# A change to a kernel

A Trainium2 kernel in Tile for eight cores. Each change is traced through the code before it is run; then its result is given, and at the end why.

## The inputs

From the reference program:

~~~python
kernel_name = 'mk_hybrid_d1_jaxref_r4_d2869d'
~~~

The reference program's inputs, by name, type and shape, before any split over the cores:

~~~text
L0_attn_a_x: bfloat16 [2, 1024, 512]
L0_attn_a_w_in: bfloat16 [2560, 512]
L0_attn_a_w_out: bfloat16 [512, 512]
L0_attn_b_Wq1: bfloat16 [512, 512]
L0_attn_b_Wq2: bfloat16 [512, 512]
L0_attn_b_Wk: bfloat16 [512, 512]
L0_attn_b_Wv: bfloat16 [512, 512]
L0_attn_b_Wlam: bfloat16 [512, 16]
L0_attn_b_Wo: bfloat16 [512, 512]
L0_ffn_w_gate_up: bfloat16 [4096, 512]
L0_ffn_w_proj: bfloat16 [512, 2048]
~~~

## The kernel

This version passes the check below. Parts that the changes do not touch are left out, as marked.

~~~python
import numpy as np
from concourse import mybir
import concourse.bass as bass
AF = mybir.ActivationFunctionType
ALU = mybir.AluOpType
AX = mybir.AxisListType
BF = mybir.dt.bfloat16
F32 = mybir.dt.float32
F16 = mybir.dt.float16
I32 = mybir.dt.int32
GROUPS = [list(range(8))]
RMS_EPS = 1.1920928955078125e-07
LN_EPS = 1e-5
NEG = -1.0e30
SCALE = 1.0 / float(np.sqrt(32.0))
def input_shard_spec():
    return {
        "L0_attn_a_x": ("core_a", ("core_b", "hbm"), None),
        "L0_attn_a_w_out": (("core_a", "core_b", "hbm"), None),
        "L0_ffn_w_gate_up": (("core_a", "core_b", "hbm"), None),
        "L0_ffn_w_proj": (None, ("core_a", "core_b", "hbm")),
    }
def bc(ap, shape):
    return ap.to_broadcast(shape)
class K:
    pass
def zipped(*gens):
    gens = list(gens)
    while gens:
        for g in list(gens):
            if next(g, 1) is not None:
                gens.remove(g)
# ... lines 33 to 56 left out
def layernorm(k, pool, src, xn, name):
    vec = k.nc.vector
    st = pool.tile([128, 6], F32, name=name + "_st")
    mv = pool.tile([128, 2], F32, name=name + "_mv")
    s = pool.tile([128, 4], F32, name=name + "_s")
    vec.bn_stats(st[:], src)
    yield
    vec.bn_aggr(mv[:], st[:])
    yield
    vec.tensor_single_scalar(s[:, 0:1], mv[:, 1:2], LN_EPS, ALU.add)
    yield
    yield from rsqrt(k, s[:, 0:1], s[:, 1:2], s[:, 2:3], s[:, 3:4])
    vec.tensor_scalar(xn, src, mv[:, 0:1], s[:, 1:2], ALU.subtract, ALU.mult)
    yield
def transpose_tokens(k, psp, xn, dst, copy, name):
    nc = k.nc
    tp = psp.tile([128, 4, 128], F16, name=name + "_tp", tag="tp")
    for c in range(4):
        nc.tensor.transpose(tp[:, c, :], xn[:, c * 128:(c + 1) * 128], k.identh[:])
    copy(dst, tp[:])
class Quant:
    def __init__(self, k, pool, w, ng, name):
        self.k, self.w, self.ng = k, w, ng
        self.s = pool.tile([128, ng], F32, name=name + "_s")
        self.sc = pool.tile([128, ng], BF, name=name + "_sc")
        self.thr = pool.tile([128, ng], F32, name=name + "_thr")
        self.A = pool.tile([128, ng, 64], BF, name=name + "_A")
        self.T = pool.tile([128, ng, 64], BF, name=name + "_T")
        self.S = pool.tile([128, ng, 64], BF, name=name + "_S")
    def scales(self):
        self.k.nc.vector.tensor_reduce(self.s[:], self.w, axis=AX.X, op=ALU.add, apply_absolute_value=True)
        yield
        yield from self.thresholds()
    def scales_scalar(self):
        for g in range(self.ng):
            self.k.nc.scalar.activation(self.A[:, g, :], self.w[:, g, :], AF.Abs, accum_out=self.s[:, g:g + 1])
    def thresholds(self):
        vec = self.k.nc.vector
        vec.tensor_scalar(self.sc[:], self.s[:], 1.0 / 64.0, 1e-8, ALU.mult, ALU.max)
        yield
        vec.tensor_single_scalar(self.thr[:], self.sc[:], 0.501953125, ALU.mult)
        yield
        vec.tensor_single_scalar(self.thr[:].bitcast(I32), self.thr[:].bitcast(I32), -65536, ALU.bitwise_and)
        yield
    def spread(self):
        pool = self.k.nc.gpsimd
        pool.tensor_copy(self.T[:], bc(self.thr[:].unsqueeze(2), [128, self.ng, 64]))
        pool.tensor_copy(self.S[:], bc(self.sc[:].unsqueeze(2), [128, self.ng, 64]))
    def words(self, ap):
        return ap.rearrange("p g f -> p (g f)").bitcast(I32)
    def magnitude(self):
        self.k.nc.vector.tensor_single_scalar(self.words(self.A[:]), self.words(self.w), 0x7FFF7FFF, ALU.bitwise_and)
    def compare(self):
        self.k.nc.vector.tensor_tensor(self.T[:], self.A[:], self.T[:], ALU.is_gt)
    def scale(self, eng):
        eng.tensor_mul(self.T[:], self.T[:], self.S[:])
    def sign(self):
        self.k.nc.vector.scalar_tensor_tensor(self.words(self.T[:]), self.words(self.w), -2147450880, self.words(self.T[:]), ALU.bitwise_and, ALU.bitwise_or)
def warm(k, psp, n):
    ps = psp.tile([128, 512], F32, name="warm_ps", tag="mm")
    for _ in range(n):
        k.nc.tensor.matmul(ps[:], k.ident[:], bc(k.zeros[:].unsqueeze(1), [128, 4, 128]), start=True, stop=True)
class FFN:
    def __init__(self, k, pool):
        self.k, self.pool, self.pend = k, pool, []
        self.xt = [pool.tile([128, 4, 128], F16, name=f"f_xt{t}") for t in range(2)]
        self.h = [[pool.tile([128, 2, 128], BF, name=f"f_h{i}_{t}") for t in range(2)] for i in range(8)]
        self.hs = [[pool.tile([128, 2, 128], BF, name=f"f_hs{i}_{t}") for t in range(2)] for i in range(8)]
        self.ms = pool.tile([128, 2, 4], F32, name="f_ms")
        self.tiles = [(i, 4 * (i % 4) + 2 * (i // 4) + hb, hb) for i in range(8) for hb in range(2)]
    def transpose(self, psp, xn, t, copy):
        transpose_tokens(self.k, psp, xn, self.xt[t][:], copy, f"f{t}")
    def square(self, keep=0):
        while len(self.pend) > keep:
            i, t = self.pend.pop(0)
            self.k.nc.scalar.activation(self.hs[i][t][:], self.h[i][t][:], AF.Square)
    def hidden(self, psp, i, t):
        k, nc = self.k, self.k.nc
        j, R = i // 4, i % 4
        ps = psp.tile([128, 4, 128], F32, name="f_gu", tag="mm")
        for gu in range(2):
            for hb in range(2):
                for c in range(4):
                    nc.tensor.matmul(ps[:, 2 * gu + hb, :], k.wg[j][:, R + 4 * gu, c, hb * 128:(hb + 1) * 128], self.xt[t][:, c, :], start=(c == 0), stop=(c == 3))
        th = self.pool.tile([128, 2, 128], BF, name="f_th", bufs=3)
        sg = self.pool.tile([128, 2, 128], BF, name="f_sg", bufs=3)
        nc.scalar.activation(th[:], ps[:, 0:2], AF.Tanh, scale=0.5)
        self.square(1)
        nc.vector.scalar_tensor_tensor(sg[:], th[:], 1.0, ps[:, 0:2], ALU.add, ALU.mult)
        nc.vector.tensor_mul(self.h[i][t][:], sg[:], ps[:, 2:4])
        self.pend.append((i, t))
    def project(self, psp, t, finish, split=False, mid=None):
        k, nc, ms = self.k, self.k.nc, self.ms[:, t]
        self.square()
        po = psp.tile([128, 512], F32, name="f_po", tag="mm")
        def part(c0, c1, n0, n1):
            for n, (i, w, hb) in list(enumerate(self.tiles))[n0:n1]:
                nc.tensor.matmul(po[:, c0:c1], self.h[i][t][:, hb, :], k.wp[:, w // 2, (w % 2) * 512 + c0:(w % 2) * 512 + c1], start=(n == 0), stop=(n == 15))
        part(0, 256 if split else 512, 0, 12)
        pss = psp.tile([128, 1], F32, name="f_ss", tag="tp")
        for n, (i, w, hb) in enumerate(self.tiles):
            nc.tensor.matmul(pss[:], self.hs[i][t][:, hb, :], k.onesc[:], start=(n == 0), stop=(n == 15))
        nc.vector.tensor_scalar(ms[:, 0:1], pss[:], 1.0 / 2048.0, 4.0 * RMS_EPS, ALU.mult, ALU.add)
        zipped(rsqrt(k, ms[:, 0:1], ms[:, 1:2], ms[:, 2:3], ms[:, 3:4]))
        if mid:
            mid()
        if split:
            part(0, 256, 12, 16)
            finish(po, ms[:, 1:2], 0, 256)
            po = psp.tile([128, 512], F32, name="f_po", tag="mm")
            part(256, 512, 0, 16)
            finish(po, ms[:, 1:2], 256, 512)
        else:
            part(0, 512, 12, 16)
            finish(po, ms[:, 1:2], 0, 512)
SHIFT_FIRST, SHIFT = 0.0, 40.0
def attention_units():
    def piece(kt, pq, off):
        r0 = (kt + 1 - pq) // 2
        return (kt, r0, off, (4 - r0) * 128)
    def expand(us, b, pq):
        return [(b, pq, pr, [piece(kt, pq, off) for kt, off in u]) for u in us for pr in range(2)]
    early = [[(0, 0)], [(2, 0), (6, 384)], [(4, 0)]]
    late = {0: [[(1, 0), (5, 384)], [(3, 0)]], 1: [[(0, 0)], [(1, 0)], [(2, 0), (6, 384)], [(3, 0), (7, 384)], [(4, 0), (5, 256)]]}
    first = [expand(early, b, 0) for b in range(2)] + [expand(late[0], b, 0) for b in range(2)]
    second = [[u for u in expand(late[1], b, 1) if u[2] == pr] for b in range(2) for pr in range(2)]
    return sum(first, []), sum(second, [])
class Attention:
    def __init__(self, k, sp, psp, q_r, k_r, v_r, y_s, bufs):
        self.k, self.sp, self.psp, self.q, self.kk, self.v, self.y, self.bufs = k, sp, psp, q_r, k_r, v_r, y_s, bufs
        first, second = attention_units()
        self.units = first + second
        self.half = len(first)
        self.st, self.P, self.acc, self.part = {}, {}, {}, {}
        self.rall = sp.tile([128, 2, 2, 2, 4, 2], F32, name="rall")
        self.bad = sp.tile([128, 2, 32], BF, name="bad")
        self.flag = sp.tile([1, 2], I32, name="flag")
        order = []
        for b in range(2):
            for early in (True, False):
                for pr in range(2):
                    order += [u for u in range(self.half) if self.units[u][0] == b and self.units[u][2] == pr and (self.units[u][3][0][0] % 2 == 0) == early]
        self.todo = order + list(range(self.half, len(self.units)))
        self.left = {}
        for u in self.todo:
            g = self.units[u][:3]
            self.left[g] = self.left.get(g, 0) + 1
    def scores(self, u):
        if u >= len(self.units):
            return
        nc, k = self.k.nc, self.k
        b, pq, pr, pieces = self.units[u]
        s = self.st[u] = self.psp.tile([128, 2, 512], F32, name="st", tag="st", bufs=2)
        diag = [off // 128 for kt, r0, off, n in pieces if kt % 2 == pq]
        for x, (kt, r0, off, n) in enumerate(pieces):
            for i in range(2):
                p0 = 32 * (2 * pr + i)
                nc.tensor.matmul(s[:, i, off:off + n].rearrange("p (r f) -> p r f", f=128), self.kk[p0:p0 + 32, 4 * b + kt // 2, (kt % 2) * 128:(kt % 2) * 128 + 128], self.q[p0:p0 + 32, 4 * b + r0:4 * b + 4, pq * 128:pq * 128 + 128], start=(x == 0), stop=(x == len(pieces) - 1 and not diag), tile_position=(p0, 0))
        if diag:
            step = diag[-1] - diag[0] or 1
            for i in range(2):
                nc.tensor.matmul(s[:, i, :].rearrange("p (a f) -> p a f", f=128)[:, diag[0]:diag[-1] + 1:step, :], k.ident[:], bc(k.maskT[:].unsqueeze(1), [128, len(diag), 128]), start=False, stop=True)
    def probs(self, u):
        nc, k = self.k.nc, self.k
        b, pq, pr, pieces = self.units[u]
        s, n, o = self.st.pop(u), sum(x[3] for x in pieces), 0
        p = self.P[u] = self.bufs[u] if u < len(self.bufs) else self.sp.tile([128, 2, 512], BF, name="P", tag="P", bufs=4)[:]
        if pq == 0 and pieces[0][0] == 0:
            nc.scalar.activation(p[:, :, 0:128], s[:, :, 0:128], AF.Exp, scale=SCALE, bias=-SHIFT_FIRST)
            o = 128
        nc.scalar.activation(p[:, :, o:n], s[:, :, o:n], AF.Exp, scale=SCALE, bias=k.nshift[:])
    def values(self, last, count):
        nc = self.k.nc
        while self.todo and self.todo[0] <= last and count:
            u = self.todo.pop(0)
            count -= 1
            b, pq, pr, pieces = self.units[u]
            g = (b, pq, pr)
            start = g not in self.acc
            if start:
                self.acc[g] = self.psp.tile([128, 4, 2, 33], F32, name="acc", tag="acc", bufs=2)
            a, p = self.acc[g], self.P.pop(u)
            self.left[g] -= 1
            for x, (kt, r0, off, n) in enumerate(pieces):
                c = (2 * (kt % 2) + pr) * 33
                for R in range(r0, 4):
                    for i in range(2):
                        o = off + (R - r0) * 128
                        nc.tensor.matmul(a[:, R, i, :], p[:, i, o:o + 128], self.v[:, 4 * b + kt // 2, c:c + 33], start=(start and x == 0 and R == r0 and i == 0), stop=(not self.left[g] and x == len(pieces) - 1 and R == 3 and i == 1))
            if not self.left[g]:
                self.combine(b, pq, pr)
    def combine(self, b, pq, pr):
        vec, sp, a = self.k.nc.vector, self.sp, self.acc[b, pq, pr]
        ra = self.rall[:, pq, b, pr]
        vec.reciprocal(ra, a[:, :, :, 32])
        y = sp.tile([128, 4, 2, 32], F32, name=f"yp{pr}", tag=f"yp{pr}", bufs=2)
        if pr == 0:
            vec.tensor_mul(y[:], a[:, :, :, 0:32], bc(ra.unsqueeze(3), [128, 4, 2, 32]))
            self.part[b, pq] = y
            return
        r = sp.tile([128, 4, 2], F32, name="r", tag="r", bufs=2)
        vec.tensor_mul(r[:], ra, self.v[:, 4 * b:4 * b + 4, 132 + 2 * pq:134 + 2 * pq])
        vec.tensor_mul(y[:], a[:, :, :, 0:32], bc(r[:].unsqueeze(3), [128, 4, 2, 32]))
        vec.tensor_sub(self.y[pq][:, 4 * b:4 * b + 4, :], self.part[b, pq][:].rearrange("p r i f -> p r (i f)"), y[:].rearrange("p r i f -> p r (i f)"))
    def check(self, pq):
        vec = self.k.nc.vector
        rv = self.rall[:, pq].rearrange("p b q r i -> p (b q r i)")
        vec.tensor_single_scalar(self.bad[:, 0], rv, 1e32, ALU.is_gt)
        vec.scalar_tensor_tensor(self.bad[:, 1], rv, 1e-35, self.bad[:, 0], ALU.is_lt, ALU.add)
    def count(self, pq, pf):
        k = self.k
        k.nc.tensor.matmul(pf, k.onesc[:], self.bad[:, 1], start=True, stop=True)
        k.nc.vector.tensor_reduce(self.flag[:, pq:pq + 1], pf, axis=AX.X, op=ALU.max)
def attention_true_max(k, tc, sp, big, score_tiles, pt, acc, q_r, k_r, v_r, y, pq):
    nc = k.nc
    qb = sp.tile([128, 1024], F16, name="qb")
    kb = sp.tile([128, 1024], F16, name="kb")
    vb = sp.tile([128, 4, 132], BF, name="vb")
    lb = sp.tile([128, 4, 2], BF, name="lb")
    yb = sp.tile([128, 4, 64], BF, name="yb")
    wide, p, ps = big[:, 0:1920], big[:, 2048:3072], big[:, 3072:4096]
    nc.gpsimd.memset(wide, 0.0)
    nc.gpsimd.affine_select(out=wide, in_=wide, pattern=[[-1, 1920]], compare_op=ALU.is_ge, fill=NEG, base=896, channel_multiplier=1)
    with tc.For_i(0, 2, name="batch") as b:
# ... lines 281 to 284 left out
        with tc.For_i(0, 4, name="tile") as t:
            qt = sp.tile([128, 128], F16, name="qt")
            mask = sp.tile([128, 1024], BF, name="mask")
            nc.vector.tensor_copy(qt[:], qb[:, bass.ds(t * 256 + pq * 128, 128)])
            nc.vector.tensor_copy(mask[:], wide[:, bass.ds(896 - pq * 128 - t * 256, 1024)])
            ss = sp.tile([128, 1024], F32, name="ss")
            nm = sp.tile([128, 1], F32, name="nm")
# ... lines 292 to 305 left out
            r = sp.tile([128, 4], F32, name="r")
            nc.vector.reciprocal(r[:], acc[:, :, 32])
            nc.vector.tensor_mul(r[:, 2:4].unsqueeze(1), r[:, 2:4].unsqueeze(1), lb[:, bass.ds(t, 1), :])
            yn = sp.tile([128, 4, 32], F32, name="yn")
            nc.vector.tensor_mul(yn[:], acc[:, :, 0:32], bc(r[:].unsqueeze(2), [128, 4, 32]))
            yt = sp.tile([128, 64], BF, name="yt")
# ... lines 312 to 314 left out
def kernel(tc, ins, outs):
# ... lines 316 to 322 left out
    with tc.sbuf_pool(name="const", bufs=1) as cp:
        ident = cp.tile([128, 128], BF, name="ident")
        identh = cp.tile([128, 128], F16, name="identh")
        maskT = cp.tile([128, 128], BF, name="maskT")
        ones = cp.tile([128, 128], BF, name="ones")
        zeros = cp.tile([128, 128], BF, name="zeros")
        half = cp.tile([128, 1], F32, name="half")
        nshift = cp.tile([128, 1], F32, name="nshift")
        k.onesc = cp.tile([128, 1], BF, name="onesc")
        selw = cp.tile([128, 28], BF, name="selw")
        selT = cp.tile([16, 512], BF, name="selT")
        k.ident, k.identh, k.zeros, k.maskT, k.nshift = ident, identh, zeros, maskT, nshift
        k.wg = [cp.tile([128, 8, 4, 256], BF, name=f"wg{j}") for j in range(2)]
        k.wp = cp.tile([128, 8, 1024], BF, name="wp")
        x2 = [cp.tile([128, 512], F32, name=f"x2_{t}") for t in range(2)]
        x3 = [cp.tile([128, 512], F32, name=f"x3_{t}") for t in range(2)]
        wpr = cp.tile([128, 4, 256], BF, name="wpr")
        Qp = Quant(k, cp, wpr[:].rearrange("p c (g f) -> p (c g) f", f=64), 16, "qp")
        wqn = cp.tile([128, 2, 4, 512], BF, name="wqn")
        wkn = cp.tile([128, 4, 512], BF, name="wkn")
        pT = cp.tile([128, 2, 512], BF, name="pT")
        xt0 = [cp.tile([128, 512], BF, name=f"xt0_{t}") for t in range(2)]
        fp = cp
        if True:
# ... lines 347 to 352 left out
            class PS:
                @staticmethod
                def tile(shape, dt, name, tag):
                    return psp.tile(shape, dt, name=name, tag=tag, bufs=2 if tag == "tp" else 6)
            wir = {y: sp.tile([64, 512], BF, name=f"wir{y}") for y in (3,)}
            wirr = sp.tile([64, 5, 512], BF, name="wirr")
            wor = sp.tile([64, 512], BF, name="wor")
            wgr = cp.tile([128, 4, 512], BF, name="wgr")
            order = (3, 1, 2, 0, 4, 5)
            winS = {y: sp.tile([128, 4, 64], BF, name=f"winS{y}") for y in order}
            winG = {y: sp.tile([128, 8, 4, 64], BF, name=f"winG{y}") for y in order}
            def fl(t):
                return t[:].rearrange("p c f -> p (c f)")
# ... lines 366 to 374 left out
            first = sp.tile([128, 1], F32, name="first")
# ... lines 376 to 378 left out
            pool.tensor_copy(identh[:], ident[:])
            pool.memset(half[:], 0.5)
            pool.memset(nshift[:], -SHIFT)
            pool.memset(zeros[:], 0.0)
            d1 = [sp.tile([128, 8, 64], F32, name=f"d1_{i}") for i in range(2)]
            pool.affine_select(out=selw[:], in_=ones[:, 0:28], pattern=[[-32, 28]], compare_op=ALU.is_ge, fill=0.0, base=12 * 32, channel_multiplier=1)
            pool.affine_select(out=selw[:], in_=selw[:], pattern=[[32, 28]], compare_op=ALU.is_ge, fill=0.0, base=31 - 12 * 32, channel_multiplier=-1)
            pool.memset(selT[:], 1.0)
# ... lines 387 to 390 left out
            def send(y):
                n_ = order.index(y)
                src = wor[:] if y == 5 else wir[3][:] if y == 3 else wirr[:, y, :]
                tp = PS.tile([128, 4, 64], BF, name="wtp", tag="tp")
                for kk in range(4):
                    pe.transpose(tp[:, kk, :], src[:, kk * 128:(kk + 1) * 128], ident[0:64, 0:64])
                act.copy(winS[y][:], tp[:])
                inc = cc_.remote_dma_broadcast_einops(winG[y][:].rearrange("p r c f -> p r (c f)"), winS[y][:].rearrange("p c f -> p (c f)"), remote_sem=cc_.sems[n_], repeat="R p f -> S p R f")
                cc_.wait_inc(cc_.sems[n_], inc, acquire=[winG[y][:]])
# ... lines 400 to 405 left out
            xn = [sp.tile([128, 512], F16, name=f"l0_xn{t}") for t in range(2)]
            xnT = sp.tile([128, 4, 256], F16, name="l0_xt")
# ... lines 408 to 410 left out
            def proj(y):
                ph = []
                for hf in range(2):
                    ps = PS.tile([128, 2, 256], F32, name=f"pj{y}", tag="mm")
                    ph.append(ps)
                    for c in range(2):
                        for kk in range(4):
                            for h in range(2):
                                pe.matmul(ps[64 * h:64 * h + 64, c, :], winG[y][:, 2 * (2 * hf + c) + h, kk, :], xnT[:, kk, :], start=(kk == 0), stop=(kk == 3), tile_position=(0, 64 * h))
                return ph
# ... lines 421 to 424 left out
            def fill0():
                Qg[0].magnitude()
                yield
                Qg[1].magnitude()
                yield
                Qg[0].compare()
                yield
# ... lines 432 to 434 left out
            def halves(shape, dt, name):
                return [sp.tile(shape, dt, name=f"{name}{i}") for i in range(2)]
# ... lines 437 to 439 left out
            L = halves([128, 8, 64], F32, "L")
# ... lines 441 to 464 left out
            cs = sp.tile([128, 32], F32, name="cs")
# ... lines 466 to 472 left out
            pm = PS.tile([128, 2, 16], F32, name="pm", tag="tp")
# ... lines 474 to 476 left out
            mq = sp.tile([128, 32], F32, name="mq")
            rq = halves([128, 32], F32, "rq")
            rw = sp.tile([128, 32], F32, name="rw")
            rqb = sp.tile([128, 32], BF, name="rqb")
            def state(i):
                vec.tensor_mul(kt[i][:], kt[i][:], v[i][:])
                yield
                vec.tensor_mul(wgt[i][:], kt[i][:], wgt[i][:])
                yield
                vec.tensor_tensor_scan(fl(L[i]), fl(a[i]), wgt[i][:], 0.0, ALU.mult, ALU.add)
                yield
                vec.tensor_copy(cs[:, 8 * i:8 * i + 8], pre[i][:, :, 63])
                vec.tensor_copy(cs[:, 16 + 8 * i:24 + 8 * i], L[i][:, :, 63])
                yield
            def rms():
                vec.tensor_scalar(mq[:], pm[:].rearrange("p t h -> p (t h)"), 1.0 / 32.0, RMS_EPS, ALU.mult, ALU.add)
                yield
                yield from rsqrt(k, mq[:], rq[0][:], rq[1][:], rw[:])
                vec.tensor_copy(rqb[:], rq[0][:])
                yield
            zipped(state(0))
            zipped(state(1))
            ev = sp.tile([128, 8, 32], F32, name="ev")
# ... lines 500 to 514 left out
            dP = sp.tile([128, 4, 33], F32, name="dP")
            dL = sp.tile([128, 4, 33], F32, name="dL")
            E = sp.tile([128, 4, 33], F32, name="E")
            evv = ev[:].rearrange("p r (z c h) -> p z c r h", z=2, c=4)
            cin = sp.tile([128, 4, 4], F32, name="cin")
# ... lines 520 to 542 left out
            gT = [cp.tile([128, 4, 256], BF, name=f"gT{j}") for j in range(2)]
            def gather(j, between=None):
                qv = Qg[j].T[:].rearrange("p (c g) f -> p c (g f)", c=2)
                tp = PS.tile([128, 4, 256], BF, name="gtp", tag="tp")
                for cc in range(2):
                    for kk in range(4):
                        pe.transpose(tp[:, kk, cc * 128:(cc + 1) * 128], qv[:, cc, kk * 128:(kk + 1) * 128], ident[:])
                if between:
                    between()
                act.copy(gT[j][:], tp[:])
                inc = cc_.remote_dma_broadcast_einops(k.wg[j][:].rearrange("p r c f -> p r (c f)"), gT[j][:].rearrange("p c f -> p (c f)"), remote_sem=cc_.sems[j], repeat="R p f -> S p R f")
                cc_.wait_inc(cc_.sems[j], inc, acquire=[k.wg[j][:]])
            M = halves([128, 8, 64], F32, "M")
# ... lines 556 to 561 left out
            rqT = sp.tile([16, 256], BF, name="rqT")
            prt = PS.tile([16, 256], BF, name="prt", tag="tp")
            pb = [PS.tile([128, 2, 256], F32, name=f"pb{i}", tag="mm") for i in range(2)]
            def spread_rms():
                warm(k, PS, 3)
                for tt in range(2):
                    pe.transpose(prt[:, tt * 128:(tt + 1) * 128], rqb[:, tt * 16:(tt + 1) * 16], ident[:])
                act.copy(rqT[:], prt[:])
# ... lines 570 to 574 left out
            po = [PS.tile([128, 512], F32, name=f"po1_{t}", tag="mm") for t in range(2)]
            def outproj(y, start, stop, tts=(0, 1), cs=range(4)):
                for tt in tts:
                    for c in cs:
                        pe.matmul(po[tt][:], y(c, tt), winG[5][:, :, c, :], start=(start and c == 0), stop=(stop and c == 3))
# ... lines 580 to 588 left out
            def pre1(tt):
                if tt == 1:
                    Qg[1].sign()
                vec.tensor_add(x2[tt][:], po[tt][:], xt0[tt][:])
                return x2[tt]
            Qp.scales_scalar()
            f_xn = [fp.tile([128, 512], F16, name=f"f_xn{t}") for t in range(2)]
# ... lines 596 to 601 left out
            wq = ap.tile([128, 4, 8, 128], BF, name="wq")
            wk = ap.tile([128, 4, 8, 4, 32], BF, name="wk")
            q_s = [ap.tile([128, 8, 128], F16, name=f"q_s{t}") for t in range(2)]
            k_s = [ap.tile([128, 8, 128], F16, name=f"k_s{t}") for t in range(2)]
            v_s = ap.tile([128, 8, 136], BF, name="v_s")
            q_r = ap.tile([128, 8, 256], F16, name="q_r")
            k_r = ap.tile([128, 8, 256], F16, name="k_r")
            v_r = ap.tile([128, 8, 136], BF, name="v_r")
            y_s = [ap.tile([128, 8, 64], BF, name=f"y_s{t}") for t in range(2)]
            y_r = [ap.tile([128, 8, 64], BF, name=f"y_r{t}") for t in range(2)]
            wv = ap.tile([128, 4, 512], BF, name="wv")
            wo = ap.tile([128, 4, 512], BF, name="wo")
            wl = ap.tile([128, 4, 16], BF, name="wl")
            mark = ap.tile([1, 16], BF, name="mark")
            def load_weights():
                nc.sync.dma_start(out=wv[:], in_=ins["L0_attn_b_Wv"].rearrange("(c p) d -> p c d", p=128))
                nc.sync.dma_start(out=wl[:], in_=ins["L0_attn_b_Wlam"].rearrange("(c p) d -> p c d", p=128))
                nc.sync.dma_start(out=wo[:], in_=ins["L0_attn_b_Wo"].rearrange("(c p) d -> p c d", p=128))
                pool.memset(v_s[:, :, 0:132].rearrange("p s (a f) -> p s a f", f=33)[:, :, :, 32:33], 1.0)
            def gather_b():
                gather(1)
                cf.__exit__(None, None, None)
            for i in range(4):
                pool.tensor_copy(wk[:, :, :, i, :], wkn[:, :, (i // 2) * 256:(i // 2) * 256 + 256].rearrange("p c (s f) -> p c s f", s=8))
            def quant_b():
                Qp.compare()
                Qp.scale(pool)
                for i in range(2):
                    pool.tensor_copy(wq[:, :, :, i * 64:(i + 1) * 64], wqn[:, i].rearrange("p c (s f) -> p c s f", s=8))
            def quant_c():
                Qp.sign()
            def quant_d():
                qpv = Qp.T[:].rearrange("p (c g) f -> p c (g f)", c=4)
                tp = PS.tile([128, 2, 512], BF, name="ptp", tag="tp")
# ... lines 636 to 646 left out
                pool.affine_select(out=maskT[:], in_=zeros[:], pattern=[[1, 128]], compare_op=ALU.is_ge, fill=NEG, base=0, channel_multiplier=-1)
            xn2 = [fp.tile([128, 512], F16, name=f"l2_xn{t}") for t in range(2)]
            xb = [fp.tile([128, 4, 128], F16, name=f"l2_xt{t}") for t in range(2)]
            def finish1(tt):
                def finish(po, r, c0, c1):
                    vec.scalar_tensor_tensor(x3[tt][:], po[:], r, x2[tt][:], ALU.mult, ALU.add)
                    zipped(layernorm(k, fp, x3[tt][:], xn2[tt][:], f"l2_{tt}"))
                return finish
# ... lines 655 to 659 left out
            for j in (0, 4):
                for t in range(2):
                    for i in range(4):
                        f1.hidden(PS, i + j, t)
                        if (i + j, t) in hooks:
                            hooks[i + j, t]()
            f1.project(PS, 0, finish1(0))
            f1.project(PS, 1, finish1(1), mid=lambda: transpose_tokens(k, PS, xn2[0], xb[0][:], act.copy, "l20"))
            p1.__exit__(None, None, None)
            v_sv = v_s[:, :, 0:132].rearrange("p s (t h f) -> p s t h f", t=2, h=2)
            v_sl = v_s[:, :, 132:136].rearrange("p s (t h) -> p s t h", t=2)
            tl = fp.tile([128, 2, 16], F32, name="tl")
# ... lines 672 to 674 left out
            s3 = tc.sbuf_pool(name="s3", bufs=1)
            sp = s3.__enter__()
            p2 = tc.psum_pool(name="ps2", bufs=1)
            psp2 = p2.__enter__()
            class PS2:
                @staticmethod
                def tile(shape, dt, name, tag):
                    return psp2.tile(shape, dt, name=name, tag="mm", bufs=2)
            def two(t):
                return t[:].rearrange("p (i g) f -> p i (g f)", i=2)
            early = [wqn[:, i, 2 * j:2 * j + 2] for i in range(2) for j in range(2)] + [w[:, 2 * j:2 * j + 2] for w in (wkn, wgr) for j in range(2)]
            early += [two(t) for t in (Qp.A, Qp.S, Qg[1].A, Qg[1].S)]
            at = Attention(k, sp, psp2, q_r, k_r, v_r, y_s, early)
            def project_qk(tt, w, s, hf):
                ps = PS2.tile([128, 4, 128], F32, name="pqk", tag="mm")
                for i in range(4):
                    for c in range(4):
                        pe.matmul(ps[:, i, :], w[:, c, hf * 4 + i, :], xb[tt][:, c, :], start=(c == 0), stop=(c == 3))
                (act.copy if tt == 0 else vec.tensor_copy)(s[tt][:, hf * 4:hf * 4 + 4, :], ps[:])
            def exchange(n_, tt, s, d):
                inc = cc_.remote_dma_broadcast_einops(d[:, :, tt * 128:(tt + 1) * 128], s[tt][:], remote_sem=cc_.sems[2 * n_ + tt], rearrange="R p S f -> S p R f")
                cc_.wait_inc(cc_.sems[2 * n_ + tt], inc, acquire=[d[:, :, tt * 128:(tt + 1) * 128]])
            def project_v(tt):
                pl = PS2.tile([128, 16], F32, name="pl", tag="mm")
                for c in range(4):
                    pe.matmul(pl[:], xb[tt][:, c, :], wl[:, c, :], start=(c == 0), stop=(c == 3))
                pv = PS2.tile([128, 512], F32, name="pv2", tag="mm")
                for c in range(4):
                    pe.matmul(pv[:], xb[tt][:, c, :], wv[:, c, :], start=(c == 0), stop=(c == 3))
                act.activation(tl[:, tt, :], pl[:], AF.Tanh, scale=0.5)
                for hf in range(2):
                    (act.copy if hf == 0 and tt == 0 else vec.tensor_copy)(v_sv[:, :, tt, hf, 0:32], pv[:, hf * 256:hf * 256 + 256].rearrange("p (s f) -> p s f", s=8))
                vec.tensor_scalar(v_sl[:, :, tt, :], tl[:, tt, :].rearrange("p (s h) -> p s h", s=8), 0.5, 0.5, ALU.mult, ALU.add)
# ... lines 708 to 711 left out
            transpose_tokens(k, PS2, xn2[1], xb[1][:], act.copy, "l21")
            project_v(0)
            project_qk(1, wkv, k_s, 0)
# ... lines 715 to 719 left out
            at.probs(0)
            at.scores(2)
            project_qk(1, wq[:], q_s, 1)
            exchange(1, 1, q_s, q_r)
            at.probs(1)
            at.scores(3)
            project_v(1)
            inc = cc_.remote_dma_broadcast_einops(v_r[:], v_s[:], remote_sem=cc_.sems[4], rearrange="R p S f -> S p R f")
            cc_.wait_inc(cc_.sems[4], inc, acquire=[v_r[:]])
            ca.__exit__(None, None, None)
            f2 = FFN(k, ap)
            x5 = [sp.tile([128, 512], BF, name=f"x5_{t}") for t in range(2)]
            yT2 = [sp.tile([128, 4, 128], BF, name=f"yT2_{t}") for t in range(2)]
            po3 = {}
            def correct(tt, score_tiles, pt, acc):
                sched.__exit__(None, None, None)
                nbad = nc.values_load(at.flag[0:1, tt:tt + 1], min_val=0, max_val=128)
                with tc.If(nbad > 0):
                    with tc.sbuf_pool(name=f"s3b{tt}", bufs=1) as sp2:
                        attention_true_max(k, tc, sp2, wqn[:].rearrange("p a c f -> p (a c f)"), score_tiles(), pt(), acc(), q_r, k_r, v_r, y_s[tt], tt)
                return tc.manual_schedule()
            def send_y(tt):
                with tc.collective(replica_groups=GROUPS, shared_outs=[y_r[tt][:]], sems=1, stream="a") as cc_:
                    inc = cc_.remote_dma_broadcast_einops(y_r[tt][:], y_s[tt][:], remote_sem=cc_.sems[0], rearrange="R p S f -> S p R f")
                    cc_.wait_inc(cc_.sems[0], inc, acquire=[y_r[tt][:]])
            def turn_y(psp, tt, copy):
                yf = y_r[tt][:].rearrange("p r f -> p (r f)")
                tp = psp.tile([128, 4, 128], BF, name="ytp", tag="tp")
                for c in range(4):
                    pe.transpose(tp[:, c, :], yf[:, c * 128:(c + 1) * 128], ident[:])
                copy(yT2[tt][:], tp[:])
            def outproj_y(psp, tt):
                po = psp.tile([128, 512], F32, name="po3", tag="mm")
                for c in range(4):
                    pe.matmul(po[:], yT2[tt][:, c, :], wo[:, c, :], start=(c == 0), stop=(c == 3))
                vec.tensor_add(x2[tt][:], po[:], x3[tt][:])
                zipped(layernorm(k, fp, x2[tt][:], f_xn[tt][:], f"f_ln{tt}"))
            N, H = len(at.units), at.half
            for u in range(2, N):
                at.probs(u)
                if u == H + 3:
                    at.count(0, PS2.tile([1, 32], F32, name="pf", tag="mm")[:])
                if u == H + 5:
                    st2 = lambda: psp2.tile([128, 2, 512], F32, name="st", tag="st", bufs=2)
                    sched = correct(0, lambda: [(lambda t: [t[:, i] for i in range(2)])(st2())][0], lambda: PS2.tile([128, 1024], BF, name="fpt", tag="mm")[:], lambda: psp2.tile([128, 4, 33], F32, name="facc", tag="acc", bufs=2))
                    sched.__enter__()
                    send_y(0)
                at.scores(u + 2)
                if u >= 6:
                    at.values(u - 1, 2)
                if u == H + 1:
                    at.check(0)
                if u == H + 8:
                    turn_y(PS2, 0, vec.tensor_copy)
                if u == H + 9:
                    outproj_y(PS2, 0)
                if u == H + 14:
                    f2.transpose(PS2, f_xn[0], 0, vec.tensor_copy)
            at.values(N, N)
            at.check(1)
            p2.__exit__(None, None, None)
            p4 = tc.psum_pool(name="ps4", bufs=1)
            psp = p4.__enter__()
            for i in range(2):
                f2.hidden(PS, i, 0)
            at.count(1, PS.tile([1, 32], F32, name="pf", tag="tp")[:])
            f2.hidden(PS, 2, 0)
            one = lambda: PS.tile([128, 512], F32, name="fst", tag="mm")[:]
            sched = correct(1, lambda: [one(), one()], lambda: PS.tile([128, 1024], BF, name="fpt", tag="tp")[:], lambda: PS.tile([128, 4, 33], F32, name="facc", tag="mm"))
            sched.__enter__()
            send_y(1)
            for i in range(3, 8):
                f2.hidden(PS, i, 0)
                if i == 5:
                    turn_y(PS, 1, act.copy)
            outproj_y(PS, 1)
            pieces = ((0, 0, 512), (1, 0, 256), (1, 256, 512))
            wk_ = wk[:].rearrange("p c s a f -> p (c s a f)")
            every = [wq[:].rearrange("p c s f -> p (c s f)").rearrange("p (r f) -> p r f", r=8)]
# ... lines 799 to 801 left out
            ov = out.rearrange("b t d -> (b t) d").rearrange("(r t p) d -> t p r d", t=2, p=128)
            def finish2(tt):
                def finish(po, r, c0, c1):
                    n_ = pieces.index((tt, c0, c1))
                    vec.scalar_tensor_tensor(x5[tt][:, c0:c1], po[:, c0:c1], r, x2[tt][:, c0:c1], ALU.mult, ALU.add)
                    inc = cc_.remote_dma_broadcast_einops(every[n_], x5[tt][:, c0:c1], remote_sem=cc_.sems[n_], repeat="R p f -> S p R f")
                    cc_.wait_inc(cc_.sems[n_], inc, acquire=[every[n_]])
                return finish
            f2.project(PS, 0, finish2(0))
            f2.transpose(PS, f_xn[1], 1, act.copy)
# ... lines 812 to 822 left out
~~~

## The check

Each version is built for the chip and then run in the instruction-level simulator with its race detector on. The run must end, and the outputs must be finite and agree with the reference within bounds. A version can fail by a data race, a semaphore race, a deadlock, NaN or inf, wrong values, a read of memory that it has not written, or a refusal by the build. The simulator fills memory that was never written with NaN and refuses most reads of bytes that still belong to an earlier tile. Tile gives a tile its slot at its first write; tiles of one tag take their slots in the order in which the code first writes them, while other ready work may be reordered; a deadlock over slots is found when the kernel is built.

## Change 1, to the kernel above

~~~diff
--- before.py
+++ after.py
@@ -170,15 +170,16 @@
             part(0, 512, 12, 16)
             finish(po, ms[:, 1:2], 0, 512)
 SHIFT_FIRST, SHIFT = 0.0, 40.0
+LIFT = (SHIFT - SHIFT_FIRST) / SCALE
 def attention_units():
     def piece(kt, pq, off):
         r0 = (kt + 1 - pq) // 2
         return (kt, r0, off, (4 - r0) * 128)
     def expand(us, b, pq):
         return [(b, pq, pr, [piece(kt, pq, off) for kt, off in u]) for u in us for pr in range(2)]
-    early = [[(0, 0)], [(2, 0), (6, 384)], [(4, 0)]]
-    late = {0: [[(1, 0), (5, 384)], [(3, 0)]], 1: [[(0, 0)], [(1, 0)], [(2, 0), (6, 384)], [(3, 0), (7, 384)], [(4, 0), (5, 256)]]}
-    first = [expand(early, b, 0) for b in range(2)] + [expand(late[0], b, 0) for b in range(2)]
+    early = [[(0, 0)], [(2, 0), (6, 384)]]
+    late = {0: [[(1, 0), (5, 384)], [(4, 0), (3, 256)]], 1: [[(0, 0)], [(1, 0)], [(2, 0), (6, 384)], [(3, 0), (7, 384)], [(4, 0), (5, 256)]]}
+    first = [expand(us, b, 0) for us, b in ((early, 0), (early[:1], 1), (late[0], 0), (early[1:], 1), (late[0], 1))]
     second = [[u for u in expand(late[1], b, 1) if u[2] == pr] for b in range(2) for pr in range(2)]
     return sum(first, []), sum(second, [])
 class Attention:
@@ -191,12 +192,8 @@
         self.rall = sp.tile([128, 2, 2, 2, 4, 2], F32, name="rall")
         self.bad = sp.tile([128, 2, 32], BF, name="bad")
         self.flag = sp.tile([1, 2], I32, name="flag")
-        order = []
-        for b in range(2):
-            for early in (True, False):
-                for pr in range(2):
-                    order += [u for u in range(self.half) if self.units[u][0] == b and self.units[u][2] == pr and (self.units[u][3][0][0] % 2 == 0) == early]
-        self.todo = order + list(range(self.half, len(self.units)))
+        self.todo = [u for b in range(2) for pr in range(2) for u in range(self.half) if self.units[u][0] == b and self.units[u][2] == pr]
+        self.todo += range(self.half, len(self.units))
         self.left = {}
         for u in self.todo:
             g = self.units[u][:3]
@@ -206,25 +203,26 @@
             return
         nc, k = self.k.nc, self.k
         b, pq, pr, pieces = self.units[u]
-        s = self.st[u] = self.psp.tile([128, 2, 512], F32, name="st", tag="st", bufs=2)
-        diag = [off // 128 for kt, r0, off, n in pieces if kt % 2 == pq]
+        first = pq == 0 and pieces[0][0] == 0
+        s = self.st[u] = self.psp.tile([128, 2, 512], F32, name="st", tag="st", bufs=3)
         for x, (kt, r0, off, n) in enumerate(pieces):
             for i in range(2):
                 p0 = 32 * (2 * pr + i)
-                nc.tensor.matmul(s[:, i, off:off + n].rearrange("p (r f) -> p r f", f=128), self.kk[p0:p0 + 32, 4 * b + kt // 2, (kt % 2) * 128:(kt % 2) * 128 + 128], self.q[p0:p0 + 32, 4 * b + r0:4 * b + 4, pq * 128:pq * 128 + 128], start=(x == 0), stop=(x == len(pieces) - 1 and not diag), tile_position=(p0, 0))
-        if diag:
-            step = diag[-1] - diag[0] or 1
-            for i in range(2):
-                nc.tensor.matmul(s[:, i, :].rearrange("p (a f) -> p a f", f=128)[:, diag[0]:diag[-1] + 1:step, :], k.ident[:], bc(k.maskT[:].unsqueeze(1), [128, len(diag), 128]), start=False, stop=True)
+                nc.tensor.matmul(s[:, i, off:off + n].rearrange("p (r f) -> p r f", f=128), self.kk[p0:p0 + 32, 4 * b + kt // 2, (kt % 2) * 128:(kt % 2) * 128 + 128], self.q[p0:p0 + 32, 4 * b + r0:4 * b + 4, pq * 128:pq * 128 + 128], start=(x == 0), stop=(x == len(pieces) - 1 and not first), tile_position=(p0, 0))
+        if first:
+            for i in range(2):
+                nc.tensor.matmul(s[:, i, 0:128], k.ident[:], k.lift[:], start=False, stop=True)
     def probs(self, u):
         nc, k = self.k.nc, self.k
         b, pq, pr, pieces = self.units[u]
-        s, n, o = self.st.pop(u), sum(x[3] for x in pieces), 0
-        p = self.P[u] = self.bufs[u] if u < len(self.bufs) else self.sp.tile([128, 2, 512], BF, name="P", tag="P", bufs=4)[:]
-        if pq == 0 and pieces[0][0] == 0:
-            nc.scalar.activation(p[:, :, 0:128], s[:, :, 0:128], AF.Exp, scale=SCALE, bias=-SHIFT_FIRST)
-            o = 128
-        nc.scalar.activation(p[:, :, o:n], s[:, :, o:n], AF.Exp, scale=SCALE, bias=k.nshift[:])
+        s, n = self.st.pop(u), sum(x[3] for x in pieces)
+        p = self.P[u] = self.bufs.pop(0) if self.bufs else self.sp.tile([128, 2, 512], BF, name="P", tag="P", bufs=6)[:]
+        nc.scalar.activation(p[:, :, 0:n], s[:, :, 0:n], AF.Exp, scale=SCALE, bias=k.nshift[:])
+        diag = [off // 128 for kt, r0, off, n in pieces if kt % 2 == pq]
+        if diag:
+            step = diag[-1] - diag[0] or 1
+            d = p.rearrange("p i (a f) -> p i a f", f=128)[:, :, diag[0]:diag[-1] + 1:step, :]
+            nc.gpsimd.affine_select(out=d, in_=d, pattern=[[0, 2], [0, len(diag)], [1, 128]], compare_op=ALU.is_ge, fill=0.0, base=0, channel_multiplier=-1)
     def values(self, last, count):
         nc = self.k.nc
         while self.todo and self.todo[0] <= last and count:
@@ -234,7 +232,7 @@
             g = (b, pq, pr)
             start = g not in self.acc
             if start:
-                self.acc[g] = self.psp.tile([128, 4, 2, 33], F32, name="acc", tag="acc", bufs=2)
+                self.acc[g] = self.psp.tile([128, 4, 2, 33], F32, name="acc", tag="acc", bufs=1)
             a, p = self.acc[g], self.P.pop(u)
             self.left[g] -= 1
             for x, (kt, r0, off, n) in enumerate(pieces):
@@ -245,6 +243,7 @@
                         nc.tensor.matmul(a[:, R, i, :], p[:, i, o:o + 128], self.v[:, 4 * b + kt // 2, c:c + 33], start=(start and x == 0 and R == r0 and i == 0), stop=(not self.left[g] and x == len(pieces) - 1 and R == 3 and i == 1))
             if not self.left[g]:
                 self.combine(b, pq, pr)
+                return
     def combine(self, b, pq, pr):
         vec, sp, a = self.k.nc.vector, self.sp, self.acc[b, pq, pr]
         ra = self.rall[:, pq, b, pr]
@@ -258,6 +257,8 @@
         vec.tensor_mul(r[:], ra, self.v[:, 4 * b:4 * b + 4, 132 + 2 * pq:134 + 2 * pq])
         vec.tensor_mul(y[:], a[:, :, :, 0:32], bc(r[:].unsqueeze(3), [128, 4, 2, 32]))
         vec.tensor_sub(self.y[pq][:, 4 * b:4 * b + 4, :], self.part[b, pq][:].rearrange("p r i f -> p r (i f)"), y[:].rearrange("p r i f -> p r (i f)"))
+    def done(self, pq):
+        return not any(self.units[u][1] == pq for u in self.todo)
     def check(self, pq):
         vec = self.k.nc.vector
         rv = self.rall[:, pq].rearrange("p b q r i -> p (b q r i)")
@@ -323,15 +324,15 @@
     with tc.sbuf_pool(name="const", bufs=1) as cp:
         ident = cp.tile([128, 128], BF, name="ident")
         identh = cp.tile([128, 128], F16, name="identh")
-        maskT = cp.tile([128, 128], BF, name="maskT")
         ones = cp.tile([128, 128], BF, name="ones")
         zeros = cp.tile([128, 128], BF, name="zeros")
         half = cp.tile([128, 1], F32, name="half")
         nshift = cp.tile([128, 1], F32, name="nshift")
+        lift = cp.tile([128, 128], BF, name="lift")
         k.onesc = cp.tile([128, 1], BF, name="onesc")
         selw = cp.tile([128, 28], BF, name="selw")
         selT = cp.tile([16, 512], BF, name="selT")
-        k.ident, k.identh, k.zeros, k.maskT, k.nshift = ident, identh, zeros, maskT, nshift
+        k.ident, k.identh, k.zeros, k.nshift, k.lift = ident, identh, zeros, nshift, lift
         k.wg = [cp.tile([128, 8, 4, 256], BF, name=f"wg{j}") for j in range(2)]
         k.wp = cp.tile([128, 8, 1024], BF, name="wp")
         x2 = [cp.tile([128, 512], F32, name=f"x2_{t}") for t in range(2)]
@@ -379,6 +380,7 @@
             pool.tensor_copy(identh[:], ident[:])
             pool.memset(half[:], 0.5)
             pool.memset(nshift[:], -SHIFT)
+            pool.memset(lift[:], LIFT)
             pool.memset(zeros[:], 0.0)
             d1 = [sp.tile([128, 8, 64], F32, name=f"d1_{i}") for i in range(2)]
             pool.affine_select(out=selw[:], in_=ones[:, 0:28], pattern=[[-32, 28]], compare_op=ALU.is_ge, fill=0.0, base=12 * 32, channel_multiplier=1)
@@ -644,7 +646,6 @@
                 cm.__exit__(None, None, None)
                 nc.sync.dma_start(out=mark[:], in_=pT[0:1, 0, 0:16])
                 load_weights()
-                pool.affine_select(out=maskT[:], in_=zeros[:], pattern=[[1, 128]], compare_op=ALU.is_ge, fill=NEG, base=0, channel_multiplier=-1)
             xn2 = [fp.tile([128, 512], F16, name=f"l2_xn{t}") for t in range(2)]
             xb = [fp.tile([128, 4, 128], F16, name=f"l2_xt{t}") for t in range(2)]
             def finish1(tt):
@@ -665,7 +666,6 @@
                             hooks[i + j, t]()
             f1.project(PS, 0, finish1(0))
             f1.project(PS, 1, finish1(1), mid=lambda: transpose_tokens(k, PS, xn2[0], xb[0][:], act.copy, "l20"))
-            p1.__exit__(None, None, None)
             v_sv = v_s[:, :, 0:132].rearrange("p s (t h f) -> p s t h f", t=2, h=2)
             v_sl = v_s[:, :, 132:136].rearrange("p s (t h) -> p s t h", t=2)
             tl = fp.tile([128, 2, 16], F32, name="tl")
@@ -674,19 +674,16 @@
             wkv = wk[:].rearrange("p c s a f -> p c s (a f)")
             s3 = tc.sbuf_pool(name="s3", bufs=1)
             sp = s3.__enter__()
-            p2 = tc.psum_pool(name="ps2", bufs=1)
-            psp2 = p2.__enter__()
             class PS2:
                 @staticmethod
-                def tile(shape, dt, name, tag):
-                    return psp2.tile(shape, dt, name=name, tag="mm", bufs=2)
+                def tile(shape, dt, name, tag="mm"):
+                    return psp2.tile(shape, dt, name=name, tag=tag if tag == "acc" else "mm", bufs=1)
             def two(t):
                 return t[:].rearrange("p (i g) f -> p i (g f)", i=2)
             early = [wqn[:, i, 2 * j:2 * j + 2] for i in range(2) for j in range(2)] + [w[:, 2 * j:2 * j + 2] for w in (wkn, wgr) for j in range(2)]
             early += [two(t) for t in (Qp.A, Qp.S, Qg[1].A, Qg[1].S)]
-            at = Attention(k, sp, psp2, q_r, k_r, v_r, y_s, early)
             def project_qk(tt, w, s, hf):
-                ps = PS2.tile([128, 4, 128], F32, name="pqk", tag="mm")
+                ps = (PS2 if tt else PS).tile([128, 4, 128], F32, name="pqk", tag="acc" if tt and hf else "mm")
                 for i in range(4):
                     for c in range(4):
                         pe.matmul(ps[:, i, :], w[:, c, hf * 4 + i, :], xb[tt][:, c, :], start=(c == 0), stop=(c == 3))
@@ -695,10 +692,10 @@
                 inc = cc_.remote_dma_broadcast_einops(d[:, :, tt * 128:(tt + 1) * 128], s[tt][:], remote_sem=cc_.sems[2 * n_ + tt], rearrange="R p S f -> S p R f")
                 cc_.wait_inc(cc_.sems[2 * n_ + tt], inc, acquire=[d[:, :, tt * 128:(tt + 1) * 128]])
             def project_v(tt):
-                pl = PS2.tile([128, 16], F32, name="pl", tag="mm")
+                pl = (PS2 if tt else PS).tile([128, 16], F32, name="pl", tag="mm")
                 for c in range(4):
                     pe.matmul(pl[:], xb[tt][:, c, :], wl[:, c, :], start=(c == 0), stop=(c == 3))
-                pv = PS2.tile([128, 512], F32, name="pv2", tag="mm")
+                pv = (PS2 if tt else PS).tile([128, 512], F32, name="pv2", tag="acc" if tt else "mm")
                 for c in range(4):
                     pe.matmul(pv[:], xb[tt][:, c, :], wv[:, c, :], start=(c == 0), stop=(c == 3))
                 act.activation(tl[:, tt, :], pl[:], AF.Tanh, scale=0.5)
@@ -709,21 +706,28 @@
                 for hf in range(2):
                     project_qk(0, w, s, hf)
                 exchange(n_, 0, s, d)
-            transpose_tokens(k, PS2, xn2[1], xb[1][:], act.copy, "l21")
+            transpose_tokens(k, PS, xn2[1], xb[1][:], act.copy, "l21")
             project_v(0)
+            p1.__exit__(None, None, None)
+            p2 = tc.psum_pool(name="ps2", bufs=1)
+            psp2 = p2.__enter__()
+            at = Attention(k, sp, psp2, q_r, k_r, v_r, y_s, early)
             project_qk(1, wkv, k_s, 0)
             project_qk(1, wkv, k_s, 1)
             exchange(0, 1, k_s, k_r)
             at.scores(0)
             at.scores(1)
             project_qk(1, wq[:], q_s, 0)
+            at.scores(2)
             at.probs(0)
-            at.scores(2)
             project_qk(1, wq[:], q_s, 1)
             exchange(1, 1, q_s, q_r)
             at.probs(1)
             at.scores(3)
+            at.probs(2)
+            at.scores(4)
             project_v(1)
+            at.scores(5)
             inc = cc_.remote_dma_broadcast_einops(v_r[:], v_s[:], remote_sem=cc_.sems[4], rearrange="R p S f -> S p R f")
             cc_.wait_inc(cc_.sems[4], inc, acquire=[v_r[:]])
             ca.__exit__(None, None, None)
@@ -755,44 +759,50 @@
                 vec.tensor_add(x2[tt][:], po[:], x3[tt][:])
                 zipped(layernorm(k, fp, x2[tt][:], f_xn[tt][:], f"f_ln{tt}"))
             N, H = len(at.units), at.half
-            for u in range(2, N):
+            step = None
+            for u in range(3, N):
                 at.probs(u)
-                if u == H + 3:
+                if step is None and at.done(0):
+                    at.check(0)
+                    step = u
+                late = u - step if step is not None else -1
+                if late == 2:
                     at.count(0, PS2.tile([1, 32], F32, name="pf", tag="mm")[:])
-                if u == H + 5:
-                    st2 = lambda: psp2.tile([128, 2, 512], F32, name="st", tag="st", bufs=2)
-                    sched = correct(0, lambda: [(lambda t: [t[:, i] for i in range(2)])(st2())][0], lambda: PS2.tile([128, 1024], BF, name="fpt", tag="mm")[:], lambda: psp2.tile([128, 4, 33], F32, name="facc", tag="acc", bufs=2))
+                if late == 3:
+                    free = psp2.tile([128, 2, 512], F32, name="st", tag="st", bufs=3)
+                    sched = correct(0, lambda: [free[:, 0], free[:, 0]], lambda: PS2.tile([128, 1024], BF, name="fpt", tag="mm")[:], lambda: free[:, 1, 0:132].rearrange("p (j f) -> p j f", j=4))
                     sched.__enter__()
                     send_y(0)
-                at.scores(u + 2)
-                if u >= 6:
+                at.scores(u + 3)
+                if u >= 8:
                     at.values(u - 1, 2)
-                if u == H + 1:
-                    at.check(0)
-                if u == H + 8:
+                if late == 6:
                     turn_y(PS2, 0, vec.tensor_copy)
-                if u == H + 9:
+                if late == 7:
                     outproj_y(PS2, 0)
-                if u == H + 14:
+                if late == 12:
                     f2.transpose(PS2, f_xn[0], 0, vec.tensor_copy)
-            at.values(N, N)
+            while at.todo:
+                at.values(N, N)
             at.check(1)
             p2.__exit__(None, None, None)
             p4 = tc.psum_pool(name="ps4", bufs=1)
             psp = p4.__enter__()
+            pf = PS.tile([1, 32], F32, name="pf", tag="tp")
             for i in range(2):
                 f2.hidden(PS, i, 0)
-            at.count(1, PS.tile([1, 32], F32, name="pf", tag="tp")[:])
+            at.count(1, pf[:])
             f2.hidden(PS, 2, 0)
             one = lambda: PS.tile([128, 512], F32, name="fst", tag="mm")[:]
-            sched = correct(1, lambda: [one(), one()], lambda: PS.tile([128, 1024], BF, name="fpt", tag="tp")[:], lambda: PS.tile([128, 4, 33], F32, name="facc", tag="mm"))
+            sched = correct(1, lambda: [one(), one()], lambda: PS.tile([128, 1024], BF, name="fpt", tag="tp")[:], lambda: PS.tile([128, 4, 33], F32, name="facc", tag="mm")[:])
             sched.__enter__()
             send_y(1)
             for i in range(3, 8):
                 f2.hidden(PS, i, 0)
                 if i == 5:
                     turn_y(PS, 1, act.copy)
-            outproj_y(PS, 1)
+                if i == 6:
+                    outproj_y(PS, 1)
             pieces = ((0, 0, 512), (1, 0, 256), (1, 256, 512))
             wk_ = wk[:].rearrange("p c s a f -> p (c s a f)")
             every = [wq[:].rearrange("p c s f -> p (c s f)").rearrange("p (r f) -> p r f", r=8)]
@@ -807,8 +817,7 @@
                     inc = cc_.remote_dma_broadcast_einops(every[n_], x5[tt][:, c0:c1], remote_sem=cc_.sems[n_], repeat="R p f -> S p R f")
                     cc_.wait_inc(cc_.sems[n_], inc, acquire=[every[n_]])
                 return finish
-            f2.project(PS, 0, finish2(0))
-            f2.transpose(PS, f_xn[1], 1, act.copy)
+            f2.project(PS, 0, finish2(0), mid=lambda: f2.transpose(PS, f_xn[1], 1, act.copy))
             for i in range(8):
                 f2.hidden(PS, i, 1)
             f2.project(PS, 1, finish2(1), split=True)
~~~

### Trace

1. The hunks, in order.
 - `LIFT` is added. The pq=0 unit list is rebuilt: (4,0) merges with (3,256), and batch 1's first units move ahead.
 - `todo` is sorted by b, pr, u.
 - `scores`: `st` goes to bufs=3, the mask matmuls go, and a lift matmul is added for the kt=0 unit.
 - `probs`: one Exp, then a gpsimd `affine_select`. Buffers come from `bufs.pop(0)`, then tag `P` with bufs 4→6.
 - `values`: `acc` bufs 2→1, return after `combine`. `done` is new.
 - Constants: `maskT` out, `lift` in.
 - The tt=0 projections and the l21 transpose use the first PSUM pool, and p1 exits later. `PS2` has one `mm` slot and borrows `acc`.
 - Loop offsets change: scores run three ahead, and steps are relative to `step`. The correction uses `free`.
 - Tail: `pf` is created earlier, `outproj_y(PS, 1)` moves to i==6, and the f2 transpose becomes `mid`.

2. PSUM space in ps2. `st` [128,2,512] F32 is 4096 B, two banks, times 3 = 6. `acc` is 4·2·33·4 = 1056 B, and its borrowed shapes [128,4,128] and [128,512] are 2048 B: 1 bank. `mm` is 1 bank. The sum is 8, exactly the bank count the Trainium skill's PSUM page gives. p1 exits before `p2` is entered, so the pools do not coexist.

3. Units. `first` has 4+2+4+2+4 = 16, so H=16; `second` has 20; N=36. For pq=0, b=0: units 0,1 are kt 0; 2,3 are (2,6); 6,7 are (1,5); 8,9 are (4,3). Batch 1 is 4,5; 10,11; 12,13; 14,15.
 Piece (4,0): r0=(4+1)//2=2, n=256. Piece (3,256): r0=4//2=2, n=256, ending at 512. Every kt from 0 to 6 appears once; kt=7 lies after query tile 6. Coverage holds.

4. Is a score read before its exchange? Units 0 to 5 have pq=0 and even kt, so they read `k_r` and `q_r` columns 0:128, filled by `exchange(n_, 0, s, d)`. Scores(6), with kt=1, is issued at u=3, after `ca.__exit__`, which follows the tt=1 exchanges. `v_r` is first read at u=8. Sound.

5. Lift. `start=(x == 0)` clears one bank per i; the lift adds on columns 0:128 with `start=False`, where bits are set. 40·sqrt(32)=226.27 becomes 226 in bf16, and 226·SCALE is 39.95, so the exponent is low by about 0.05. Does that bias the result? Query tile 0 has only kt=0 in its sum, so the factor cancels in `combine`'s reciprocal. Columns 128 on keep the plain shift. `pool.memset(lift[:], LIFT)` writes the operand long before its first read.

6. Mask after Exp. Partition is key and free index is query; `[1, 128]` with multiplier -1 and `is_ge` keeps query ≥ key, as `maskT` did. For (2,0),(6,384), diag=[0,3], step=3, slice 0:4:3, giving blocks 0 and 3. For (4,0),(3,256) only kt 4 matches, block 0. For pq=1, (4,0),(5,256): diag=[2].
 The operand is SBUF bf16, three free dimensions with partition in dim 0, on gpsimd without PSUM: legal by the Trainium skill's SBUF and PSUM pages. The ring's first read by `values` comes later in code through the same AP, so Tile orders ACT, gpsimd, PE. Masked scores now pass through Exp unmasked; overflow would need a score above about 88 in tile 0 or 128 elsewhere. No line suggests inputs of that size.

7. `values` by hand: u=8 takes 0,2; u=9 takes 6,8 and combines; u=10: 1,3; u=11: 7,9, combine; u=12: 4,10; u=13: 12; u=14: none; u=15: 14, combine; u=16: 5,11; u=17: 13,15, combine; u=18: 16,17; u=19: 18; u=20: 19; u=21: 20, combine. Then one a trip; the closing `while at.todo` takes unit 35.
 `acc` with one slot: each new group begins after the previous `combine`, whose reads precede the new `start` matmul in code. No slot cycle.

8. P ring. `early` holds 4+4+4 = 12 buffers, for units 0 to 11. Units 12 to 17 fill six slots. P(18) is written at u=18, and P(12) was consumed at u=13; 14 at u=15; 13 and 15 at u=17; 16 and 17 at u=18. Each reuse follows a release. The same holds in the steady state, where live P is about two.

9. `st` ring. Scores 0,1,2 precede probs(0); scores(3) follows probs(1), 4 follows probs(2), and 5 needs slot 2, also freed by probs(2). In the loop scores(u+3) follows probs(u). At u=21 the live tiles are 22 and 23, and `free` fits the third slot. It is used in the If, and scores(24) comes after. Closed.

10. Correction timing. At u=18 `done(0)` is true, and all four pq=0 combines were issued by u=17, so `check(0)` reads a full `rall[:, 0]`. `count` comes at u=20, correction at u=21, `turn_y` at 24, `outproj_y` at 25, f2 transpose at 30. All lie below 36. `wqn`, the scratch, held P of units 0 to 3, consumed by u=10.
 `[free[:, 0], free[:, 0]]` shares one bank between halves; whether the body copies half 0 before half 1 stands in omitted lines of `attention_true_max`. It runs only when `nbad > 0`. The acc view is 132 = 4·33, in bank 1.

11. SBUF: two more P buffers add 4096 B; `lift` replaces `maskT` byte for byte. The pools of `Qg` and of the first FFN are in omitted lines, so the total cannot be formed. The printed tiles make the kernel look fairly full, so this stays a small open risk.

12. Pool lifetime and engine order. `PS` looks up `psp`, which stays the p1 pool until ps4, so `project_qk(0, ...)`, `project_v(0)` and l21 land in p1 before it exits. `s3` is SBUF, opened while PSUM p1 is open; nothing printed couples them.
 Does the new gpsimd select block a remote send? The one for unit 0 waits on tt=0 data, which every core sends earlier in its own code; sends for tt=1 do not feed it. No cross-core cycle.

13. Tail. `pf` is first written at `count`, with no other `tp` write between. With `mid`, `pss` is read by `tensor_scalar` before the transpose takes the other `tp` slot. `f_xn[1]` is written by `outproj_y` at i==6, before `project`. `turn_y` at i==5 writes `yT2[1]` before that. Ordered.

14. Weighing: no certain fault. The riskiest new access is the in-place gpsimd select on P, closed by `in_=d` on the same AP that `values` later reads. What remains is SBUF space and the fallback body in omitted lines. The forecast is a pass.

Verdict before the run: it passes the check (chance of passing: 77 in 100).

### Result

The version passed the check.

## Why change 1 passed

A near version deadlocked:

~~~text
concourse.bass_interp.DeadlockException: Deadlock detected!
Tile acc_1649 (needed by I-1650, InstMatmult from kernel.py::245) is waiting for a slot of tag 'acc' (without tag= or offset=, a tile's tag is its name) of pool 'ps2' (bufs=1); all of that tag's slots are held by acc_1622.
If the tiles on a line above must be live at the same time, raise bufs= for their tag or give some of them another tag.
Core 0, ins I-1651, InstMatmult from kernel.py::245 deadlocked waiting for instruction I-1650, InstMatmult from kernel.py::245 to start in instruction I-1651
[cut]
~~~

From that version to this one (the hunks that bear on the fault; 9 others are left out):

~~~diff
--- before.py
+++ after.py
@@ -192,10 +193,6 @@
         self.bad = sp.tile([128, 2, 32], BF, name="bad")
         self.flag = sp.tile([1, 2], I32, name="flag")
-        order = []
-        for b in range(2):
-            for early in (True, False):
-                for pr in range(2):
-                    order += [u for u in range(self.half) if self.units[u][0] == b and self.units[u][2] == pr and (self.units[u][3][0][0] % 2 == 0) == early]
-        self.todo = order + list(range(self.half, len(self.units)))
+        self.todo = [u for b in range(2) for pr in range(2) for u in range(self.half) if self.units[u][0] == b and self.units[u][2] == pr]
+        self.todo += range(self.half, len(self.units))
         self.left = {}
         for u in self.todo:
~~~

The tightest place is tag `acc`, now `bufs=1`. A group's tile stays live from its first `start` matmul until `combine` has read it, so a second group may not open before that. In the passing version, `self.todo` is sorted by `b`, then `pr`, over the pq=0 units. It runs 0, 2, 6, 8 and then `combine`; then 1, 3, 7, 9 and `combine`; batch 1 follows in the same way. Only one accumulator is ever open.

The near version already had the single slot but kept the list `order`, with `early` outside `pr`. The near version's unit list is not among the printed hunks; with the starting kernel's list, batch 0 begins 0, 2, 4, then 1, 3, 5. After unit 4, group (0,0,0) has then used three of its five units, yet unit 1 opens (0,0,1). The first tile can be released only after its late units, which stand behind unit 1 in TensorE's program order. The message shows this shape: `acc_1649` waits for tag `acc` of `ps2`, held by `acc_1622`, for a matmul. That these two are the pr=0 and pr=1 tiles of batch 0 is likely; the message does not name the groups.

The starting kernel used the same interleaved order, protected by `bufs=2` on `acc`. The deciding rule comes from the code and the message: tiles live together need as many slots. No program was built, so nothing reaches a chip.

The trace in hindsight. The forecast was right. Step 7 decided it: its hand run shows each group reaching `combine` before the next one's `start` matmul, which is the property the near version lacks. Recounted, its trips hold, as do H=16, N=36, the eight banks, the twelve early buffers and `step` at u=18. 

The pass settles step 11's doubt about SBUF space, which rested on left-out pools. Step 10's doubt about `[free[:, 0], free[:, 0]]` rests on omitted lines of `attention_true_max`. The version built with it, but whether the branch under `nbad > 0` was taken is not shown.

To carry over. When a change cuts an accumulator tag to one slot, list the order in which work units are consumed and check that each accumulation group reaches its last reader before the next group's first write.
